# Six of eight row blocks on the split-precision path, one shared row buffer for the first layer norm, and start-up loads spread over two DMA queues

A Trainium2 kernel in raw Bass, reviewed for correctness before it was run.

## The reference

~~~python
import numpy as np
import jax
import jax.numpy as jnp
def _softmax(x, axis=-1):
    return jax.nn.softmax(x, axis=axis)
def _gelu(x):
    return jax.nn.gelu(x, approximate=True)
def _silu(x):
    return jax.nn.silu(x)
def _sigmoid(x):
    return jax.nn.sigmoid(x)
def _layernorm(x, axis=-1, eps=1e-05):
    m = jnp.mean(x, axis=axis, keepdims=True)
    v = jnp.var(x, axis=axis, keepdims=True)
    return (x - m) / jnp.sqrt(v + eps)
def _scatter_add(tgt, idx, src, axis=0):
    return tgt.at[idx].add(src)
def _segment_sum(src, seg, n):
    return jax.ops.segment_sum(src, seg, n)
kernel_name = 'mk_adj_resnorm_d2_adj_r2_c0c3eb'
def setup_inputs(seed: int=0):
    np.random.seed(seed)
    _w = jnp.asarray
    def _rec_inputs():
        import jax
        import jax.numpy as jnp
        _gk = jax.random.key(seed)
        x = -8.776e-05 + 1 * jax.random.normal(jax.random.fold_in(_gk, 1), (4096, 128), jnp.float32)
        _a = jax.random.bernoulli(jax.random.fold_in(_gk, 2), 0.000976562, (4096, 4096))
        _a = jnp.logical_or(_a, jnp.eye(4096, dtype=bool))
        _af = _a.astype(jnp.float32)
        _af = _af * jax.random.uniform(jax.random.fold_in(_gk, 3), (4096, 4096), jnp.float32, 0.05, 1)
        adj = _af
        return (x, adj)
    x, adj = _rec_inputs()
    def _L0_gnn_setup():
        import jax, jax.numpy as jnp
        import numpy as np
        N = 10000
        D = 128
        F = 128
        K = F // 8
        key = jax.random.key(seed)
        k1, k2, k3, k4, k5 = jax.random.split(key, 5)
        h = jax.random.normal(k1, (N, D), dtype=jnp.float32)
        adj = jax.random.uniform(k2, (N, N), dtype=jnp.float32)
        W1 = jax.random.normal(k3, (D, K), dtype=jnp.float32) * 0.05
        W2 = jax.random.normal(k4, (K, D, F), dtype=jnp.float32) * 0.05
        b = jax.random.normal(k5, (K, F), dtype=jnp.float32) * 0.05
        return {'h': h, 'adj': adj, 'W1': W1, 'W2': W2, 'b': b}
    _L0_gnn_all = _L0_gnn_setup()
    _L0_gnn_in = {k: v for k, v in _L0_gnn_all.items() if k in ('W1', 'W2', 'b')}
    del _L0_gnn_all
    def _L1_gnn_setup():
        import jax, jax.numpy as jnp
        import numpy as np
        N = 4096
        D = 128
        CUTOFF = 1.0
        MU = 1.0
        SIGMA = 0.5
        def sensitivity(r, mu, sigma):
            return jnp.exp(-(1.0 / r - 1.0 / mu) ** 2 / (2.0 * sigma * sigma))
        key = jax.random.key(seed)
        k_z, k_d, k_w = jax.random.split(key, 3)
        z = jax.random.normal(k_z, (N, D), dtype=jnp.float32)
        dist_matrix = jax.random.uniform(k_d, (N, N), dtype=jnp.float32) * 2.0 + 0.05
        W = jax.random.normal(k_w, (D, D), dtype=jnp.float32)
        B = jnp.zeros((D,), dtype=jnp.float32)
        return {'z': z, 'dist_matrix': dist_matrix, 'W': W, 'B': B}
    _L1_gnn_all = _L1_gnn_setup()
    _L1_gnn_in = {k: v for k, v in _L1_gnn_all.items() if k in ('W', 'B')}
    del _L1_gnn_all
    return {'x': x, 'adj': adj, 'L0_gnn_W1': _L0_gnn_in['W1'], 'L0_gnn_W2': _L0_gnn_in['W2'], 'L0_gnn_b': _L0_gnn_in['b'], 'L1_gnn_W': _L1_gnn_in['W'], 'L1_gnn_B': _L1_gnn_in['B']}
def reference(x, adj, L0_gnn_W1, L0_gnn_W2, L0_gnn_b, L1_gnn_W, L1_gnn_B):
    import jax
    import jax.numpy as jnp
    def _L0_gnn_ref(h, adj, W1, W2, b):
        import jax, jax.numpy as jnp
        import numpy as np
        N = 10000
        D = 128
        F = 128
        K = F // 8
        node = h @ W1
        hw = jnp.einsum('nc,kcf->nkf', h, W2)
        x = jnp.einsum('nk,nkf->nf', node, hw)
        x = adj @ x
        x = x + node @ b
        return jax.nn.relu(x)
    def _L1_gnn_ref(z, dist_matrix, W, B):
        import jax, jax.numpy as jnp
        import numpy as np
        N = 4096
        D = 128
        CUTOFF = 1.0
        MU = 1.0
        SIGMA = 0.5
        def sensitivity(r, mu, sigma):
            return jnp.exp(-(1.0 / r - 1.0 / mu) ** 2 / (2.0 * sigma * sigma))
        msg = z @ W + B
        sens = sensitivity(dist_matrix, MU, SIGMA)
        weights = jnp.where(dist_matrix < CUTOFF, sens, 0.0)
        return weights @ msg
    x = _layernorm(x + _L0_gnn_ref(x, adj, L0_gnn_W1, L0_gnn_W2, L0_gnn_b), axis=-1)
    x = _layernorm(x + _L1_gnn_ref(x, adj, L1_gnn_W, L1_gnn_B), axis=-1)
    return x
_drawn_inputs = setup_inputs
def setup_inputs(seed=0):
    import zlib
    import numpy as np
    out = dict(_drawn_inputs(seed))
    spreads = {'L1_gnn_B': (0.0, 0.592)}
    factors = {}
    for name, (base, spread) in spreads.items():
        noise = np.random.default_rng([zlib.crc32(name.encode()), seed]).standard_normal(out[name].shape)
        drawn = base * np.exp(spread * noise) if base else spread * noise
        out[name] = jnp.asarray(drawn.astype(out[name].dtype))
    for name, factor in factors.items():
        out[name] = (out[name] * factor).astype(out[name].dtype)
    return out
~~~

## The kernel before

This version passed the check below.

~~~python
from contextlib import ExitStack
import concourse.bass as bass
from concourse import mybir
F32 = mybir.dt.float32
F32R = mybir.dt.float32r
ALU = mybir.AluOpType
ACT = mybir.ActivationFunctionType
P = 128
CH = 4
BW = CH * P
EPS = 1e-5
TINY = 2.0 ** -60
ROW_RING = 4
WT_RING = 8
LATE_SLOTS = 2
L1_BANKS = 4
HW_BANKS = (4, 2)
COL_LAG = 12
SPLIT = (1, 3, 5, 7)
SPLIT_LEAD = 2
DVE_SQUARED = (1, 3, 5, 6, 7)
def at_least(engine, semaphore, count):
    if count > 0:
        engine.wait_ge(semaphore, count)
def block_of(tensor, index):
    return tensor[:, bass.ds(index * BW, BW)]
def flat(tile):
    return tile.rearrange("p c n -> p (c n)")
def gnn_kernel(nc, adjT, xT, W1, W1T, W2, b0, W, B, outT):
    NB = adjT.shape[0]
    K = W1.shape[1]
    D = xT.shape[0]
    N = NB * BW
    KG = CH
    QUARTERS = K // KG
    HALF = CH // 2
    GROUPS = HALF * QUARTERS
    STEPS = HALF * K
    FOLDS = HALF * (K.bit_length() - 1)
    TILES = NB * NB
    assert D == P and xT.shape[1] == N and HALF == 2 and NB == WT_RING
    def mask_step(m):
        return exp_step(m) - 1
    def exp_step(m):
        return 2 * m + 1 if m < 6 else m + COL_LAG - 5
    def is_split(i):
        return i % NB in SPLIT
    def splits_before(i):
        return (i // NB) * len(SPLIT) + len([g for g in SPLIT if g < i % NB])
    def split_tile(n):
        return (n // len(SPLIT)) * NB + SPLIT[n % len(SPLIT)]
    def on_dve(m):
        return m % NB in DVE_SQUARED
    def on_dve_before(m):
        return (m // NB) * len(DVE_SQUARED) + len([g for g in DVE_SQUARED if g < m % NB])
    def on_act_before(m):
        return m - on_dve_before(m)
    STEP_COUNT = TILES + COL_LAG + 1
    masks_at = {}
    exps_at = {}
    for m in range(TILES):
        masks_at.setdefault(mask_step(m), []).append(m)
        exps_at.setdefault(exp_step(m), []).append(m)
    with ExitStack() as ctx:
        def sb(name, shape, dt=F32, stack=ctx):
            return stack.enter_context(nc.sbuf_tensor(name, shape, dt))
        def psum(name, shape, stack=ctx):
            return stack.enter_context(nc.psum_tensor(name, shape, F32))
        def sem(name):
            return ctx.enter_context(nc.semaphore(name))
        x0 = sb("x0", [P, NB * CH, P])
        if SPLIT:
            x0_hi = sb("x0_hi", [P, len(SPLIT) * CH, P], F32R)
            x0_lo = sb("x0_lo", [P, len(SPLIT) * CH, P], F32R)
        sumT = sb("sumT", [P, N])
        row_in = [sb(f"row_in_{s}", [P, CH, BW]) for s in range(ROW_RING)]
        wt = [sb(f"wt_{s}", [P, CH, BW]) for s in range(WT_RING - LATE_SLOTS)]
        x_row = sb("x_row", [P, 2, BW])
        W_sb = sb("W_sb", [P, P])
        W1_sb = sb("W1_sb", [P, K])
        W1T_sb = sb("W1T_sb", [K, P])
        b0_sb = sb("b0_sb", [K, P])
        W1b = sb("W1b", [P, P])
        B_sb = sb("B_sb", [P, CH, P])
        mean_w = sb("mean_w", [P, P])
        centre_w = sb("centre_w", [P, P])
        with ExitStack() as first:
            node = sb("node", [P, 2, CH, K], F32, first)
            x_in = sb("x_in", [P, 2, BW], F32, first)
            x_hi = sb("x_hi", [P, 2, BW], F32R, first)
            x_lo = sb("x_lo", [P, 2, BW], F32R, first)
            part_acc = sb("part_acc", [P, HALF, P], F32, first)
            W2_in = sb("W2_in", [P, K, P], F32, first)
            W2_hi = sb("W2_hi", [P, K, P], F32R, first)
            W2_lo = sb("W2_lo", [P, K, P], F32R, first)
            prods = sb("prods", [P, HALF, K, P], F32, first)
        wt += [sb(f"wt_{s}", [P, CH, BW]) for s in range(WT_RING - LATE_SLOTS, WT_RING)]
        if SPLIT:
            adj_hi = [sb(f"adj_hi_{s}", [P, CH, BW], F32R) for s in range(2)]
            adj_lo = [sb(f"adj_lo_{s}", [P, CH, BW], F32R) for s in range(2)]
        y = sb("y", [P, BW])
        sq = sb("sq", [P, 2, BW])
        rstd = sb("rstd", [P, 2, BW])
        x1T = sb("x1T", [P, BW])
        msg = sb("msg", [P, 2, CH, P])
        acc_ps = psum("acc_ps", [P, 2, BW])
        node_ps = [acc_ps[:, s, 0:CH * K] for s in range(2)]
        with ExitStack() as first:
            hw_ps = [psum(f"hw_ps_{half}", [P, banks, KG, P], first) for half, banks in enumerate(HW_BANKS)]
        l1_ps = psum("l1_ps", [P, L1_BANKS, BW])
        yc_ps = psum("yc_ps", [P, BW])
        var_ps = psum("var_ps", [P, BW])
        w1b_ps = var_ps[:, 0:P]
        msg_ps = var_ps.rearrange("p (c f) -> p c f", f=P)
        var2_ps = [yc_ps, var_ps]
        const_in = sem("const_in")
        w1_in = sem("w1_in")
        w2_in = [sem(f"w2_in_{q}") for q in range(QUARTERS)]
        x_in_sem = [sem(f"x_in_{s}") for s in range(2)]
        x_row_in = [sem(f"x_row_in_{s}") for s in range(2)]
        row_tile_in = [sem(f"row_tile_in_{s}") for s in range(ROW_RING)]
        wt_in = [sem(f"wt_in_{s}") for s in range(WT_RING)]
        mean_w_filled = sem("mean_w_filled")
        centre_w_filled = sem("centre_w_filled")
        sum_cleared = sem("sum_cleared")
        w1b_made = sem("w1b_made")
        w1b_copied = sem("w1b_copied")
        w2_hi_made = sem("w2_hi_made")
        w2_lo_made = sem("w2_lo_made")
        x_hi_made = sem("x_hi_made")
        x_lo_made = sem("x_lo_made")
        node_made = sem("node_made")
        node_copied = sem("node_copied")
        hw_made = [sem(f"hw_made_{h}") for h in range(2)]
        prods_made = sem("prods_made")
        fold_step = sem("fold_step")
        sum_step = sem("sum_step")
        x0_hi_made = sem("x0_hi_made")
        x0_lo_made = sem("x0_lo_made")
        adj_hi_made = sem("adj_hi_made")
        adj_lo_made = sem("adj_lo_made")
        row_tile_done = sem("row_tile_done")
        acc_done = sem("acc_done")
        y_made = sem("y_made")
        yc_made = sem("yc_made")
        sq_made = sem("sq_made")
        var_made = sem("var_made")
        ln_var_made = sem("ln_var_made")
        rstd_made = sem("rstd_made")
        x1_made = sem("x1_made")
        x1_added = sem("x1_added")
        msg_made = sem("msg_made")
        msg_copied = sem("msg_copied")
        mask_made = sem("mask_made")
        ln_made = sem("ln_made")
        inv_made = sem("inv_made")
        dve_square_made = sem("dve_square_made")
        act_square_made = sem("act_square_made")
        wts_made = sem("wts_made")
        col_tile_done = sem("col_tile_done")
        sum_added = sem("sum_added")
        yc2_made = sem("yc2_made")
        sq2_made = sem("sq2_made")
        var2_made = sem("var2_made")
        ln_var2_made = sem("ln_var2_made")
        rstd2_made = sem("rstd2_made")
        out_made = sem("out_made")
        out_stored = sem("out_stored")
        CONSTS = 4 * 16
        block = ctx.enter_context(nc.Block())
        @block.sync
        def _(sp):
            def load_row_tile(i):
                before = i - ROW_RING
                if before >= 0 and is_split(before):
                    sp.wait_ge(adj_lo_made, splits_before(before) + 1)
                elif before >= 0:
                    sp.wait_ge(row_tile_done, before + 1)
                sp.dma_start(row_in[i % ROW_RING][:, :, :], adjT[i // NB, i % NB]).then_inc(row_tile_in[i % ROW_RING], 16)
            def load_wt(t):
                at_least(sp, col_tile_done, t - WT_RING + 1)
                sp.dma_start(wt[t % WT_RING][:, :, :], adjT[t % NB, t // NB]).then_inc(wt_in[t % WT_RING], 16)
            def load_x_row(r):
                at_least(sp, y_made, r - 1)
                sp.dma_start(x_row[:, r % 2, :], block_of(xT, r)).then_inc(x_row_in[r % 2], 16)
            def load_x(g):
                at_least(sp, x_lo_made, g - 1)
                at_least(sp, node_made, g - 1)
                sp.dma_start(x_in[:, g % 2, :], block_of(xT, g)).then_inc(x_in_sem[g % 2], 16)
            def load_W2(q):
                ks = slice(q * KG, (q + 1) * KG)
                sp.dma_start(W2_in[:, ks, :], W2[ks].rearrange("k c f -> c k f")).then_inc(w2_in[q], 16)
            load_x(0)
            load_W2(0)
            sp.dma_start(W1_sb[:, :], W1).then_inc(w1_in, 16)
            for q in range(1, QUARTERS):
                load_W2(q)
            load_x(1)
            sp.dma_start(W1T_sb[:, :], W1T).then_inc(const_in, 16)
            sp.dma_start(b0_sb[:, :], b0).then_inc(const_in, 16)
            sp.dma_start(W_sb[:, :], W).then_inc(const_in, 16)
            sp.dma_start(B_sb[:, :, :], B).then_inc(const_in, 16)
            load_x_row(0)
            for g in (2, 3):
                load_x(g)
            for i in range(ROW_RING):
                load_row_tile(i)
            for t in range(WT_RING - LATE_SLOTS):
                load_wt(t)
            for g in range(4, NB):
                load_x(g)
            sp.wait_ge(sum_step, NB * STEPS)
            sp.wait_ge(fold_step, NB * FOLDS)
            for t in range(WT_RING - LATE_SLOTS, WT_RING):
                load_wt(t)
            for i in range(TILES + COL_LAG):
                if i % NB == 1 and i // NB + 1 < NB:
                    load_x_row(i // NB + 1)
                if i + ROW_RING < TILES:
                    load_row_tile(i + ROW_RING)
                t = i - COL_LAG
                if t >= 0 and t + WT_RING < TILES:
                    load_wt(t + WT_RING)
            for j in range(NB):
                sp.wait_ge(out_made, j + 1)
                sp.dma_start(block_of(outT, j), block_of(sumT, j)).then_inc(out_stored, 16)
            sp.wait_ge(out_stored, 16 * NB)
        @block.tensor
        def _(pe):
            def node_product(g):
                s = g % 2
                pe.wait_ge(x_in_sem[s], 16 * (g // 2 + 1))
                at_least(pe, node_copied, g - 1)
                for c in range(CH):
                    mm = pe.matmul(node_ps[s][:, c * K:(c + 1) * K], x_in[:, s, c * P:(c + 1) * P], W1_sb[:, :],
                                   start=True, stop=True)
                mm.then_inc(node_made, 1)
            def hidden(g):
                s = g % 2
                pe.wait_ge(x_lo_made, g + 1)
                for n in range(GROUPS):
                    for half in range(2):
                        banks = HW_BANKS[half]
                        if half == 0:
                            c, q = n % 2, n // 2
                            at_least(pe, sum_step, g * STEPS + (n - banks) // 2 * 2 * KG + 2 * KG)
                        else:
                            c, q = HALF + n // QUARTERS, n % QUARTERS
                            at_least(pe, prods_made, g * GROUPS + n + 1 - banks)
                        if g == 0:
                            pe.wait_ge(w2_lo_made, q + 1)
                        out = hw_ps[half][:, n % banks, :, :]
                        nodes = slice(c * P, (c + 1) * P)
                        ks = slice(q * KG, (q + 1) * KG)
                        pe.matmul(out, x_hi[:, s, nodes], W2_hi[:, ks, :], start=True, stop=False)
                        pe.matmul(out, x_hi[:, s, nodes], W2_lo[:, ks, :], start=False, stop=False)
                        pe.matmul(out, x_lo[:, s, nodes], W2_hi[:, ks, :], start=False,
                                  stop=True).then_inc(hw_made[half], 1)
                    if n == GROUPS // 2 - 1 and g + 1 < NB:
                        node_product(g + 1)
            def row_tile(i):
                r, g = i // NB, i % NB
                acc = acc_ps[:, r % 2, :]
                if g == 0:
                    at_least(pe, y_made, r - 1)
                if is_split(i):
                    n = splits_before(i)
                    if r == 0:
                        pe.wait_ge(x0_lo_made, n + 1)
                    pe.wait_ge(adj_lo_made, n + 1)
                    hi, lo = adj_hi[n % 2], adj_lo[n % 2]
                    for c in range(CH):
                        k = SPLIT.index(g) * CH + c
                        pe.matmul(acc, x0_hi[:, k, :], hi[:, c, :], start=(g == 0 and c == 0), stop=False)
                        pe.matmul(acc, x0_hi[:, k, :], lo[:, c, :], start=False, stop=False)
                        mm = pe.matmul(acc, x0_lo[:, k, :], hi[:, c, :], start=False, stop=False)
                else:
                    if r == 0:
                        pe.wait_ge(sum_step, (g + 1) * STEPS)
                        pe.wait_ge(fold_step, (g + 1) * FOLDS)
                    pe.wait_ge(row_tile_in[i % ROW_RING], 16 * (i // ROW_RING + 1))
                    for c in range(CH):
                        mm = pe.matmul(acc, x0[:, g * CH + c, :], row_in[i % ROW_RING][:, c, :],
                                       start=(g == 0 and c == 0), stop=False)
                mm.then_inc(row_tile_done, 1)
            def node_bias(r):
                pe.wait_ge(x_row_in[r % 2], 16 * (r // 2 + 1))
                if r == 0:
                    pe.wait_ge(w1b_copied, 1)
                pe.matmul(acc_ps[:, r % 2, :], W1b[:, :], x_row[:, r % 2, :], start=False, stop=True).then_inc(acc_done, 1)
            def centre(r):
                pe.wait_ge(y_made, r + 1)
                if r == 0:
                    pe.wait_ge(centre_w_filled, 2)
                pe.matmul(yc_ps[:, :], centre_w[:, :], y[:, :], start=True, stop=True).then_inc(yc_made, 1)
            def variance(r):
                pe.wait_ge(sq_made, r + 1)
                at_least(pe, msg_copied, r)
                pe.matmul(var_ps[:, :], mean_w[:, :], sq[:, 0, :], start=True, stop=True).then_inc(var_made, 1)
            def messages(r):
                pe.wait_ge(x1_made, r + 1)
                pe.wait_ge(ln_var_made, r + 1)
                for c in range(CH):
                    mm = pe.matmul(msg_ps[:, c, :], x1T[:, c * P:(c + 1) * P], W_sb[:, :], start=True, stop=True)
                mm.then_inc(msg_made, 1)
            def col_tile(t):
                c, j = t // NB, t % NB
                if j == 0:
                    pe.wait_ge(msg_copied, c + 1)
                at_least(pe, sum_added, t - L1_BANKS + 1)
                pe.wait_ge(wts_made, t + 1)
                for k in range(CH):
                    mm = pe.matmul(l1_ps[:, t % L1_BANKS, :], msg[:, c % 2, k, :], wt[t % WT_RING][:, k, :],
                                   start=(k == 0), stop=(k == CH - 1))
                mm.then_inc(col_tile_done, 1)
            def centre2(j):
                pe.wait_ge(sum_added, TILES - NB + j + 1)
                at_least(pe, out_made, j - 1)
                pe.matmul(acc_ps[:, j % 2, :], centre_w[:, :], block_of(sumT, j), start=True,
                          stop=True).then_inc(yc2_made, 1)
            def variance2(j):
                pe.wait_ge(sq2_made, j + 1)
                at_least(pe, ln_var2_made, j - 1)
                pe.matmul(var2_ps[j % 2][:, :], mean_w[:, :], sq[:, j % 2, :], start=True,
                          stop=True).then_inc(var2_made, 1)
            pe.wait_ge(w1_in, 16)
            node_product(0)
            for g in range(NB):
                hidden(g)
            pe.wait_ge(const_in, CONSTS)
            pe.wait_ge(sum_step, NB * STEPS)
            pe.wait_ge(prods_made, NB * GROUPS)
            pe.matmul(w1b_ps, W1T_sb[:, :], b0_sb[:, :], start=True, stop=True).then_inc(w1b_made, 1)
            pe.wait_ge(mean_w_filled, 1)
            for i in range(STEP_COUNT + 2):
                r, g = i // NB, i % NB
                if i < TILES:
                    row_tile(i)
                    if g == NB - 1:
                        node_bias(r)
                if g == 0 and 1 <= r <= NB:
                    centre(r - 1)
                if g == 3 and 1 <= r <= NB:
                    messages(r - 1)
                t = i - COL_LAG
                if 0 <= t < TILES:
                    col_tile(t)
                if g == 1 and 1 <= r <= NB:
                    variance(r - 1)
                j = t - (TILES - NB)
                if 0 <= j - 1 < NB:
                    centre2(j - 1)
                if 0 <= j - 2 < NB:
                    variance2(j - 2)
        @block.scalar
        def _(act):
            def copy_node(g):
                s = g % 2
                act.wait_ge(node_made, g + 1)
                at_least(act, sum_step, (g - 1) * STEPS)
                at_least(act, prods_made, (g - 1) * GROUPS)
                act.activation(node[:, s, :, :], node_ps[s].rearrange("p (c k) -> p c k", k=K),
                               ACT.Copy).then_inc(node_copied, 1)
            def first_stage(g):
                s = g % 2
                act.wait_ge(node_copied, g + 1)
                for n in range(GROUPS):
                    c2, q = n // QUARTERS, n % QUARTERS
                    act.wait_ge(hw_made[1], g * GROUPS + n + 1)
                    if q == 0:
                        at_least(act, fold_step, (g - 1) * FOLDS + (c2 + 1) * FOLDS // HALF)
                    for kk in range(KG):
                        k = q * KG + kk
                        op = act.activation(prods[:, c2, k, :], hw_ps[1][:, n % HW_BANKS[1], kk, :], ACT.Copy,
                                            scale=node[:, s, HALF + c2, k:k + 1])
                    op.then_inc(prods_made, 1)
                    if n == GROUPS - 3 and g + 1 < NB:
                        copy_node(g + 1)
            def take_ln(t):
                w = wt[t % WT_RING]
                act.wait_ge(mask_made, t + 1)
                act.activation(w[:, :, :], w[:, :, :], ACT.Ln, bias=TINY).then_inc(ln_made, 1)
            def take_inverse(t):
                w = wt[t % WT_RING]
                act.wait_ge(ln_made, t + 1)
                act.activation(w[:, :, :], w[:, :, :], ACT.Exp, scale=-1.0).then_inc(inv_made, 1)
            def take_square(t):
                w = wt[t % WT_RING]
                act.wait_ge(inv_made, t + 1)
                act.activation(w[:, :, :], w[:, :, :], ACT.Square, bias=-1.0).then_inc(act_square_made, 1)
            def take_exp(t):
                w = wt[t % WT_RING]
                if on_dve(t):
                    act.wait_ge(dve_square_made, on_dve_before(t) + 1)
                    act.activation(w[:, :, :], w[:, :, :], ACT.Exp, bias=-2.0, scale=-2.0).then_inc(wts_made, 1)
                else:
                    act.wait_ge(act_square_made, on_act_before(t) + 1)
                    act.activation(w[:, :, :], w[:, :, :], ACT.Exp, scale=-2.0).then_inc(wts_made, 1)
            def square(r):
                act.wait_ge(yc_made, r + 1)
                at_least(act, var_made, r)
                act.activation(sq[:, 0, :], yc_ps[:, :], ACT.Square).then_inc(sq_made, 1)
            def inverse_root(r):
                act.wait_ge(var_made, r + 1)
                at_least(act, x1_made, r)
                act.activation(rstd[:, 0, :], var_ps[:, :], ACT.Ln, bias=EPS).then_inc(ln_var_made, 1)
                act.wait_ge(ln_var_made, r + 1)
                act.activation(rstd[:, 0, :], rstd[:, 0, :], ACT.Exp, scale=-0.5).then_inc(rstd_made, 1)
            def square2(j):
                act.wait_ge(yc2_made, j + 1)
                at_least(act, var2_made, j - 1)
                act.activation(sq[:, j % 2, :], acc_ps[:, j % 2, :], ACT.Square).then_inc(sq2_made, 1)
            def inverse_root2(j):
                act.wait_ge(var2_made, j + 1)
                at_least(act, out_made, j - 1)
                act.activation(rstd[:, j % 2, :], var2_ps[j % 2][:, :], ACT.Ln, bias=EPS).then_inc(ln_var2_made, 1)
                act.wait_ge(ln_var2_made, j + 1)
                act.activation(rstd[:, j % 2, :], rstd[:, j % 2, :], ACT.Exp, scale=-0.5).then_inc(rstd2_made, 1)
            act.preload_act_table_set("natural_log_exp_and_others")
            copy_node(0)
            for g in range(NB):
                first_stage(g)
            left = []
            for i in range(STEP_COUNT + 2):
                r, g = i // NB, i % NB
                if g == 1 and 1 <= r <= NB:
                    square(r - 1)
                if g == 2 and 1 <= r <= NB:
                    inverse_root(r - 1)
                for t in exps_at.get(i, []):
                    take_ln(t)
                    take_inverse(t)
                for t in left:
                    take_exp(t)
                left = []
                for t in exps_at.get(i, []):
                    if on_dve(t):
                        left.append(t)
                    else:
                        take_square(t)
                        take_exp(t)
                j = i - COL_LAG - (TILES - NB)
                if 0 <= j - 2 < NB:
                    inverse_root2(j - 2)
                if 0 <= j - 1 < NB:
                    square2(j - 1)
        @block.vector
        def _(dve):
            def round_x(g):
                s = g % 2
                dve.wait_ge(x_in_sem[s], 16 * (g // 2 + 1))
                for half in range(2):
                    at_least(dve, hw_made[half], (g - 1) * GROUPS)
                dve.tensor_copy(x_hi[:, s, :], x_in[:, s, :]).then_inc(x_hi_made, 1)
                dve.wait_ge(x_hi_made, g + 1)
                dve.tensor_tensor(x_lo[:, s, :], x_in[:, s, :], x_hi[:, s, :], ALU.subtract).then_inc(x_lo_made, 1)
            def sum_over_k(g):
                s = g % 2
                dve.wait_ge(node_copied, g + 1)
                for q in range(QUARTERS):
                    dve.wait_ge(hw_made[0], g * GROUPS + 2 * q + 2)
                    for kk in range(KG):
                        for c in range(HALF):
                            k = q * KG + kk
                            acc = part_acc[:, c, :]
                            hw = hw_ps[0][:, (2 * q + c) % HW_BANKS[0], kk, :]
                            scale = node[:, s, c, k:k + 1]
                            at_least(dve, sum_step, g * STEPS + 2 * k + c - 1)
                            if k == 0:
                                dve.tensor_scalar(acc, hw, scale, None, ALU.mult).then_inc(sum_step, 1)
                            else:
                                out = x0[:, g * CH + c, :] if k == K - 1 else acc
                                dve.scalar_tensor_tensor(out=out, in0=hw, scalar=scale, in1=acc, op0=ALU.mult,
                                                         op1=ALU.add).then_inc(sum_step, 1)
                    if q == 1 and g + 1 < NB:
                        round_x(g + 1)
            def split_x0(g):
                n = SPLIT.index(g)
                mine = slice(n * CH, (n + 1) * CH)
                whole = slice(g * CH, (g + 1) * CH)
                dve.wait_ge(sum_step, (g + 1) * STEPS)
                dve.wait_ge(fold_step, (g + 1) * FOLDS)
                dve.tensor_copy(x0_hi[:, mine, :], x0[:, whole, :]).then_inc(x0_hi_made, 1)
                dve.wait_ge(x0_hi_made, n + 1)
                dve.tensor_tensor(x0_lo[:, mine, :], x0[:, whole, :], x0_hi[:, mine, :],
                                  ALU.subtract).then_inc(x0_lo_made, 1)
            def split_row_tile(i):
                n = splits_before(i)
                hi, lo = adj_hi[n % 2], adj_lo[n % 2]
                whole = row_in[i % ROW_RING]
                dve.wait_ge(row_tile_in[i % ROW_RING], 16 * (i // ROW_RING + 1))
                if n >= 2:
                    dve.wait_ge(row_tile_done, split_tile(n - 2) + 1)
                dve.tensor_copy(flat(hi[:, :, :]), flat(whole[:, :, :])).then_inc(adj_hi_made, 1)
                dve.wait_ge(adj_hi_made, n + 1)
                dve.tensor_tensor(flat(lo[:, :, :]), flat(whole[:, :, :]), flat(hi[:, :, :]),
                                  ALU.subtract).then_inc(adj_lo_made, 1)
            def mask(t):
                w = flat(wt[t % WT_RING][:, :, :])
                dve.wait_ge(wt_in[t % WT_RING], 16 * (t // WT_RING + 1))
                dve.scalar_tensor_tensor(out=w, in0=w, scalar=1.0, in1=w, op0=ALU.is_lt,
                                         op1=ALU.mult).then_inc(mask_made, 1)
            def take_square(t):
                w = flat(wt[t % WT_RING][:, :, :])
                dve.wait_ge(inv_made, t + 1)
                dve.scalar_tensor_tensor(out=w, in0=w, scalar=2.0, in1=w, op0=ALU.subtract,
                                         op1=ALU.mult).then_inc(dve_square_made, 1)
            def residual(r):
                dve.wait_ge(acc_done, r + 1)
                at_least(dve, yc_made, r)
                dve.scalar_tensor_tensor(out=y[:, :], in0=acc_ps[:, r % 2, :], scalar=0.0, in1=x_row[:, r % 2, :],
                                         op0=ALU.max, op1=ALU.add).then_inc(y_made, 1)
            def scale_row(r):
                dve.wait_ge(rstd_made, r + 1)
                at_least(dve, msg_made, r)
                dve.tensor_tensor(x1T[:, :], yc_ps[:, :], rstd[:, 0, :], ALU.mult).then_inc(x1_made, 1)
            def add_row(r):
                dve.wait_ge(x1_made, r + 1)
                if r == 0:
                    dve.wait_ge(sum_cleared, 1)
                at_least(dve, sum_added, (r - 1) * NB + r + 1 if r + (r - 1) * NB <= NB * r - 3 else (r - 2) * NB + r + 1)
                dve.tensor_tensor(block_of(sumT, r), block_of(sumT, r), x1T[:, :], ALU.add).then_inc(x1_added, 1)
            def copy_messages(r):
                dve.wait_ge(msg_made, r + 1)
                at_least(dve, col_tile_done, (r - 1) * NB)
                dve.tensor_tensor(msg[:, r % 2, :, :], msg_ps[:, :, :], B_sb[:, :, :], ALU.add).then_inc(msg_copied, 1)
            def add_part(t):
                j = t % NB
                dve.wait_ge(col_tile_done, t + 1)
                at_least(dve, sum_added, t - NB + 1)
                if NB * (j + 1) + 2 < t + COL_LAG + 1:
                    dve.wait_ge(x1_added, j + 1)
                dve.tensor_tensor(block_of(sumT, j), l1_ps[:, t % L1_BANKS, :], block_of(sumT, j),
                                  ALU.add).then_inc(sum_added, 1)
            def split_W2(q):
                ks = slice(q * KG, (q + 1) * KG)
                dve.wait_ge(w2_in[q], 16)
                dve.tensor_copy(W2_hi[:, ks, :], W2_in[:, ks, :]).then_inc(w2_hi_made, 1)
                dve.wait_ge(w2_hi_made, q + 1)
                dve.tensor_tensor(W2_lo[:, ks, :], W2_in[:, ks, :], W2_hi[:, ks, :],
                                  ALU.subtract).then_inc(w2_lo_made, 1)
            def finish(j):
                dve.wait_ge(rstd2_made, j + 1)
                dve.tensor_tensor(block_of(sumT, j), acc_ps[:, j % 2, :], rstd[:, j % 2, :],
                                  ALU.mult).then_inc(out_made, 1)
            round_x(0)
            for q in range(QUARTERS):
                split_W2(q)
            for g in range(NB):
                sum_over_k(g)
                if g - 1 in SPLIT:
                    split_x0(g - 1)
            for half in range(2):
                dve.wait_ge(hw_made[half], NB * GROUPS)
            dve.wait_ge(fold_step, NB * FOLDS)
            for i in range(SPLIT_LEAD):
                if is_split(i):
                    split_row_tile(i)
            if NB - 1 in SPLIT:
                split_x0(NB - 1)
            dve.wait_ge(w1b_made, 1)
            dve.tensor_copy(W1b[:, :], w1b_ps).then_inc(w1b_copied, 1)
            for i in range(STEP_COUNT + 4):
                r, g = i // NB, i % NB
                if g == 0 and 1 <= r <= NB:
                    residual(r - 1)
                if g == 4 and 1 <= r <= NB:
                    copy_messages(r - 1)
                if 0 <= i - COL_LAG - 1 < TILES:
                    add_part(i - COL_LAG - 1)
                if i + SPLIT_LEAD < TILES and is_split(i + SPLIT_LEAD):
                    split_row_tile(i + SPLIT_LEAD)
                for t in masks_at.get(i, []):
                    mask(t)
                if g == 2 and 1 <= r <= NB:
                    scale_row(r - 1)
                    add_row(r - 1)
                for t in exps_at.get(i, []):
                    if on_dve(t):
                        take_square(t)
                j = i - COL_LAG - (TILES - NB) - 3
                if 0 <= j < NB:
                    finish(j)
        @block.gpsimd
        def _(pool):
            def fold(g):
                step = g * FOLDS
                for c2 in range(HALF):
                    pool.wait_ge(prods_made, g * GROUPS + (c2 + 1) * QUARTERS)
                    left = K // 2
                    while left:
                        out = x0[:, bass.ds(g * CH + HALF + c2, 1), :] if left == 1 else prods[:, c2, 0:left, :]
                        if left < K // 2:
                            pool.wait_ge(fold_step, step)
                        pool.tensor_tensor(out, prods[:, c2, 0:left, :], prods[:, c2, left:2 * left, :],
                                           ALU.add).then_inc(fold_step, 1)
                        step = step + 1
                        left //= 2
            pool.memset(mean_w[:, :], 1.0 / D).then_inc(mean_w_filled, 1)
            pool.memset(centre_w[:, :], -1.0 / D).then_inc(centre_w_filled, 1)
            pool.wait_ge(centre_w_filled, 1)
            pool.affine_select(out=centre_w[:, :], in_=centre_w[:, :], pattern=[[-1, P]], compare_op=ALU.not_equal,
                               fill=1.0 - 1.0 / D, base=0, channel_multiplier=1).then_inc(centre_w_filled, 1)
            pool.memset(sumT[:, :], 0.0).then_inc(sum_cleared, 1)
            for g in range(NB):
                fold(g)
def kernel(x, adj, L0_gnn_W1, L0_gnn_W2, L0_gnn_b, L1_gnn_W, L1_gnn_B):
    import numpy as np
    import concourse.bacc as bacc
    from concourse.bass_utils import run_bass_kernel_spmd
    x, adj, W1, W2, b0, W, B = (np.asarray(a) for a in (x, adj, L0_gnn_W1, L0_gnn_W2, L0_gnn_b, L1_gnn_W, L1_gnn_B))
    n, d = x.shape
    blocks = n // BW
    adjT = adj.reshape(blocks, BW, blocks, CH, P).transpose(0, 2, 4, 3, 1)
    arrays = {
        "adjT": adjT, "xT": x.T, "W1": W1, "W1T": W1.T, "W2": W2, "b0": b0, "W": W,
        "B": np.broadcast_to(B, (P, CH, d)),
    }
    arrays = {f"{name}_dram": np.ascontiguousarray(a) for name, a in arrays.items()}
    nc = bacc.Bacc("TRN2", target_bir_lowering=False, num_devices=1)
    args = [nc.dram_tensor(name, a.shape, mybir.dt.from_np(a.dtype), kind="ExternalInput").ap()
            for name, a in arrays.items()]
    outT = nc.dram_tensor("outT_dram", (d, n), F32, kind="ExternalOutput").ap()
    gnn_kernel(nc, *args, outT)
    result = run_bass_kernel_spmd(nc, [arrays], core_ids=[0])
    return np.ascontiguousarray(result.results[0]["outT_dram"].T)
~~~

## The change

More adjacency blocks go through the three-matmul high/low path instead of the full fp32 matmul: six per row rather than four. To pay for the extra split work on the vector engine, one of its squares moves to the scalar engine. The normalised row `x1T` takes over the storage of `y`, which frees the SBUF that the larger `x0_hi` and `x0_lo` need. W1 and the first quarter of W2 are issued from the scalar engine's queue, so that the first matmuls can start earlier.

~~~diff
--- before.py
+++ after.py
@@ -15,11 +15,11 @@
 LATE_SLOTS = 2
 L1_BANKS = 4
 HW_BANKS = (4, 2)
 COL_LAG = 12
-SPLIT = (1, 3, 5, 7)
+SPLIT = (1, 2, 3, 5, 6, 7)
 SPLIT_LEAD = 2
-DVE_SQUARED = (1, 3, 5, 6, 7)
+DVE_SQUARED = (1, 3, 5, 7)
 def at_least(engine, semaphore, count):
     if count > 0:
         engine.wait_ge(semaphore, count)
 def block_of(tensor, index):
@@ -100,9 +100,9 @@
             adj_lo = [sb(f"adj_lo_{s}", [P, CH, BW], F32R) for s in range(2)]
         y = sb("y", [P, BW])
         sq = sb("sq", [P, 2, BW])
         rstd = sb("rstd", [P, 2, BW])
-        x1T = sb("x1T", [P, BW])
+        x1T = y
         msg = sb("msg", [P, 2, CH, P])
         acc_ps = psum("acc_ps", [P, 2, BW])
         node_ps = [acc_ps[:, s, 0:CH * K] for s in range(2)]
         with ExitStack() as first:
@@ -167,8 +167,11 @@
         out_made = sem("out_made")
         out_stored = sem("out_stored")
         CONSTS = 4 * 16
         block = ctx.enter_context(nc.Block())
+        def load_W2(queue, q):
+            ks = slice(q * KG, (q + 1) * KG)
+            queue.dma_start(W2_in[:, ks, :], W2[ks].rearrange("k c f -> c k f")).then_inc(w2_in[q], 16)
         @block.sync
         def _(sp):
             def load_row_tile(i):
                 before = i - ROW_RING
@@ -186,16 +189,11 @@
             def load_x(g):
                 at_least(sp, x_lo_made, g - 1)
                 at_least(sp, node_made, g - 1)
                 sp.dma_start(x_in[:, g % 2, :], block_of(xT, g)).then_inc(x_in_sem[g % 2], 16)
-            def load_W2(q):
-                ks = slice(q * KG, (q + 1) * KG)
-                sp.dma_start(W2_in[:, ks, :], W2[ks].rearrange("k c f -> c k f")).then_inc(w2_in[q], 16)
             load_x(0)
-            load_W2(0)
-            sp.dma_start(W1_sb[:, :], W1).then_inc(w1_in, 16)
             for q in range(1, QUARTERS):
-                load_W2(q)
+                load_W2(sp, q)
             load_x(1)
             sp.dma_start(W1T_sb[:, :], W1T).then_inc(const_in, 16)
             sp.dma_start(b0_sb[:, :], b0).then_inc(const_in, 16)
             sp.dma_start(W_sb[:, :], W).then_inc(const_in, 16)
@@ -415,8 +413,10 @@
                 at_least(act, out_made, j - 1)
                 act.activation(rstd[:, j % 2, :], var2_ps[j % 2][:, :], ACT.Ln, bias=EPS).then_inc(ln_var2_made, 1)
                 act.wait_ge(ln_var2_made, j + 1)
                 act.activation(rstd[:, j % 2, :], rstd[:, j % 2, :], ACT.Exp, scale=-0.5).then_inc(rstd2_made, 1)
+            act.dma_start(W1_sb[:, :], W1).then_inc(w1_in, 16)
+            load_W2(act, 0)
             act.preload_act_table_set("natural_log_exp_and_others")
             copy_node(0)
             for g in range(NB):
                 first_stage(g)
@@ -506,14 +506,15 @@
                 dve.scalar_tensor_tensor(out=w, in0=w, scalar=2.0, in1=w, op0=ALU.subtract,
                                          op1=ALU.mult).then_inc(dve_square_made, 1)
             def residual(r):
                 dve.wait_ge(acc_done, r + 1)
-                at_least(dve, yc_made, r)
+                at_least(dve, msg_made, r)
+                at_least(dve, x1_added, r)
                 dve.scalar_tensor_tensor(out=y[:, :], in0=acc_ps[:, r % 2, :], scalar=0.0, in1=x_row[:, r % 2, :],
                                          op0=ALU.max, op1=ALU.add).then_inc(y_made, 1)
             def scale_row(r):
                 dve.wait_ge(rstd_made, r + 1)
-                at_least(dve, msg_made, r)
+                dve.wait_ge(yc_made, r + 1)
                 dve.tensor_tensor(x1T[:, :], yc_ps[:, :], rstd[:, 0, :], ALU.mult).then_inc(x1_made, 1)
             def add_row(r):
                 dve.wait_ge(x1_made, r + 1)
                 if r == 0:
~~~

## The check

The check is the build for the chip, then a run in the instruction-level simulator with its race detector on. The run must end, and the outputs must be finite and agree with the reference within bounds. The ways it can end:

A. it passes
B. a data race: two accesses to the same memory (SBUF, PSUM or DRAM) that nothing orders, a PSUM bank conflict among them
C. a semaphore race: a wait that different increments can meet, or an increment or clear that is not ordered with a wait and can change what the wait sees
D. deadlock or hang: instructions wait on each other for ever, whether the build finds the cycle, the simulator stops, or the run times out
E. NaN or inf turns up in an output or on the way
F. wrong values: finite, but they differ from the reference by more than the check allows
G. a read of memory that was never written or still holds another tile's data, or an access out of bounds
H. the build refuses the kernel: no space, an operand or instruction that the hardware rules do not allow, or a check of the builder such as low-precision accumulation
I. the chip stops the program with an error

## The review, before the run

**SBUF space.** This place deserves the least trust.
- With NB = 8 and K = 16, the lasting tensors take 148,544 B per partition. `x0_hi` and `x0_lo` are now 12,288 B each.
- The `first` group adds 54,784 B, which makes 203,328 B.
- After it is released, two `wt` slots, four `adj` tiles, `y`, `sq`, `rstd` and `msg` add 63,488 B, which makes 212,032 B.
- The Trainium skill's SBUF page gives about 208 KiB usable, or 212,992 B. That leaves 960 B. A separate `x1T` would have overflowed, so the aliasing is what makes it fit. Small constants should fit in the rest.

**Overlap with the first stage.** Only `msg` moves, by 2 KiB, to offset 58 KiB past the start of the `first` group, which ends at 53.5 KiB. `y` still lies over `prods`, and the vector engine has waited `fold_step, NB * FOLDS`.

**`x1T = y`.** Write-after-read pairs of accesses:
- `residual(r)` overwrites x1 of row r-1. Its readers are `messages(r-1)`, covered by `at_least(dve, msg_made, r)`, and `add_row(r-1)`, covered by `at_least(dve, x1_added, r)`.
- The dropped `yc_made` wait in `residual` is covered, because `scale_row(r-1)` has already waited `yc_made` for r on the same engine.
- `scale_row(r)` overwrites `y` while `centre(r)` may read it. The new `dve.wait_ge(yc_made, r + 1)` closes that.
- `scale_row` loses its `msg_made` wait, but `residual(r)` made the same wait earlier.
- `yc_ps` is rewritten by `centre(r)` after `y_made`. That follows `scale_row(r-1)` through `x1_made` and `add_row`.

**Split ring.** There are two `adj_hi`/`adj_lo` slots, and `splits_before` and `split_tile` both use `len(SPLIT)` = 6.
- Vector step i splits tile i+2 after `row_tile_done >= split_tile(n - 2) + 1`.
- For targets g = 1, 2, 5, 6 that is tile i-1. For g = 3 and 7 it is tile i, the tightest case.
- At i%8 = 1, tensor step i-1 holds `centre`, which needs `residual` from vector step i-1.
- At i%8 = 5, tensor step i-1 may hold a `col_tile` with j = 0. It needs `copy_messages` from vector step i-1.
- Both are already issued, so there is no cycle. `adj_lo` of tile i itself comes from vector step i-2.

**Row ring.** `load_row_tile(i+4)` waits `adj_lo_made` of tile i if it is split, otherwise `row_tile_done`. Blocks 0 and 4 remain unsplit. `start` is set only at g = 0, c = 0, so the accumulation group still opens on an unsplit tile.

**`split_x0`.** It runs for g = 1, 2, 3, 5, 6 and then 7, which matches `SPLIT.index`. Its wait on fold g needs tensor, scalar and pool work of round g. None of that waits for later vector work.

**DVE_SQUARED.** The counts use `len(DVE_SQUARED)` = 4 throughout, and `on_act_before` is the complement. `left` is drained before the same step's own exp, so `wts_made` rises in tile order. The last tile, 63, is squared on the vector engine at step 70 and its exp runs at 71, inside the loop. A masked zero gives about 2^60, whose square is finite in fp32, and exp returns 0 on either route.

**Start-up loads.** `w1_in` and `w2_in[0]` each still get one increment of 16, now from the scalar queue. `load_W2` is defined before both users. The sync queue loads quarters 1 to 3, so none is loaded twice or missed.

**Numerics.** The added blocks use the same hi·hi + hi·lo + lo·hi form that already passed for four blocks.

Chances: A 0.87, B 0.03, C 0.01, D 0.03, E 0.005, F 0.015, G 0.005, H 0.03, I 0.005.

Forecast: A

## The result

The version passed the check. It also gave the right result on a Trainium2 chip.

## An earlier try

An earlier version of this change was refused by the build:

~~~text
AssertionError: ran out of SBUF while allocating tensor msg (dt.float32[128, 2, 4, 128]); need 4096B, have 2848B (base=226496, top=229344)
  line 624, in kernel: gnn_kernel(nc, *args, outT)
  line 105, in gnn_kernel: msg = sb("msg", [P, 2, CH, P])
  line 66, in sb: return stack.enter_context(nc.sbuf_tensor(name, shape, dt))
~~~

From that version to this one:

~~~diff
--- before.py
+++ after.py
@@ -101,7 +101,7 @@
         y = sb("y", [P, BW])
         sq = sb("sq", [P, 2, BW])
         rstd = sb("rstd", [P, 2, BW])
-        x1T = sb("x1T", [P, BW])
+        x1T = y
         msg = sb("msg", [P, 2, CH, P])
         acc_ps = psum("acc_ps", [P, 2, BW])
         node_ps = [acc_ps[:, s, 0:CH * K] for s in range(2)]
@@ -168,6 +168,9 @@
         out_stored = sem("out_stored")
         CONSTS = 4 * 16
         block = ctx.enter_context(nc.Block())
+        def load_W2(queue, q):
+            ks = slice(q * KG, (q + 1) * KG)
+            queue.dma_start(W2_in[:, ks, :], W2[ks].rearrange("k c f -> c k f")).then_inc(w2_in[q], 16)
         @block.sync
         def _(sp):
             def load_row_tile(i):
@@ -187,14 +190,9 @@
                 at_least(sp, x_lo_made, g - 1)
                 at_least(sp, node_made, g - 1)
                 sp.dma_start(x_in[:, g % 2, :], block_of(xT, g)).then_inc(x_in_sem[g % 2], 16)
-            def load_W2(q):
-                ks = slice(q * KG, (q + 1) * KG)
-                sp.dma_start(W2_in[:, ks, :], W2[ks].rearrange("k c f -> c k f")).then_inc(w2_in[q], 16)
             load_x(0)
-            load_W2(0)
-            sp.dma_start(W1_sb[:, :], W1).then_inc(w1_in, 16)
             for q in range(1, QUARTERS):
-                load_W2(q)
+                load_W2(sp, q)
             load_x(1)
             sp.dma_start(W1T_sb[:, :], W1T).then_inc(const_in, 16)
             sp.dma_start(b0_sb[:, :], b0).then_inc(const_in, 16)
@@ -416,6 +414,8 @@
                 act.activation(rstd[:, j % 2, :], var2_ps[j % 2][:, :], ACT.Ln, bias=EPS).then_inc(ln_var2_made, 1)
                 act.wait_ge(ln_var2_made, j + 1)
                 act.activation(rstd[:, j % 2, :], rstd[:, j % 2, :], ACT.Exp, scale=-0.5).then_inc(rstd2_made, 1)
+            act.dma_start(W1_sb[:, :], W1).then_inc(w1_in, 16)
+            load_W2(act, 0)
             act.preload_act_table_set("natural_log_exp_and_others")
             copy_node(0)
             for g in range(NB):
@@ -507,12 +507,13 @@
                                          op1=ALU.mult).then_inc(dve_square_made, 1)
             def residual(r):
                 dve.wait_ge(acc_done, r + 1)
-                at_least(dve, yc_made, r)
+                at_least(dve, msg_made, r)
+                at_least(dve, x1_added, r)
                 dve.scalar_tensor_tensor(out=y[:, :], in0=acc_ps[:, r % 2, :], scalar=0.0, in1=x_row[:, r % 2, :],
                                          op0=ALU.max, op1=ALU.add).then_inc(y_made, 1)
             def scale_row(r):
                 dve.wait_ge(rstd_made, r + 1)
-                at_least(dve, msg_made, r)
+                dve.wait_ge(yc_made, r + 1)
                 dve.tensor_tensor(x1T[:, :], yc_ps[:, :], rstd[:, 0, :], ALU.mult).then_inc(x1_made, 1)
             def add_row(r):
                 dve.wait_ge(x1_made, r + 1)
~~~

## Which parts matter

Each of these was run through the same check:

- the change without its part at lines 190 to 197 (from `def load_W2(q):`) of the kernel before: failed with a data race ("RaceCondition: Single-core race (core 0) / WRITE(W2_in) without proper synchronization with prior op WRITE(W2_in) that updates w2_in_0 to 16, but this WRITE only waited on w2_in_0 >= 0. Both are SDMA packets (numbered per (queue, engine) ring, over the whole run, in the order their producers registered them): prior is packets on HWDGE queue of SP (qSPDynamicHW) engines 0,1,2,3,4,5,6,7,8,9,10,11,12,13,14,15 (#1 on engine 0); current is packets on HWDGE queue of Activation (qActDynamicHW) engines 0,1,2,3,4,5,6,7,8,9,10,11,12,13,14,15 (#1 on engine 0): diff")
- the change without its part at lines 419 to 419 (from `act.preload_act_table_set("natural_log_exp_and_others")`) of the kernel before: deadlocked ("DeadlockException: Deadlock detected! / simulate(): machine quiescent with 26 timeline(s) still parked — deadlock: /   core 0 I-2201: parked on SemWait { wait: SyncWait { sync_type: semaphore, id: 131, ant_name: Some("node_made"), wait_mode: sem_ge_imm, wait_value: Some(1), wait_reg: None }, receive_overhead_ns: 8 }")

## Why

The version holds because six split blocks, with the other tensors as they are, do not fit beside a separate `x1T` but fit with `x1T = y`, and every pair of accesses to the shared row that includes a write is ordered by a semaphore wait.

**Space.** The earlier try already had six split blocks but a separate `x1T`. The build refused it at `msg`: "need 4096B, have 2848B (base=226496, top=229344)". It was 1,248 B short. `x0_hi` and `x0_lo` had each grown from 8,192 B to 12,288 B. Dropping the 2,048 B `x1T` puts `msg` at 224,448 and its end at 228,544, which leaves 800 B. Any further tensor above 800 B at that point would be refused again (not run).

**One row for `y` and `x1T`.**
- Write of x1 over `y`: `scale_row(r)` must follow the read by `centre(r)`. The line is `dve.wait_ge(yc_made, r + 1)`. The chain `yc_made`, `sq_made`, `var_made`, `rstd_made` already implies it, through `square`, `variance` and `inverse_root`.
- Write of `y` over x1: `residual(r)` must follow `messages(r-1)` and `add_row(r-1)`. The lines are `at_least(dve, msg_made, r)` and `at_least(dve, x1_added, r)`. The first repeats a wait that `copy_messages(r-1)` makes at step 8r+4, before `residual(r)` at step 8(r+1). The second is not always repeated elsewhere. For r = 4, `residual` stands at step 40 ahead of `add_part(27)`, which is the first `add_part` to wait for `x1_added` at 4.
- The old `yc_made` wait in `residual` may go, because `scale_row(r-1)` has made it on the same engine.

Keeping the old waits with the new alias would leave no `x1_added` wait between `add_row(r-1)` and `residual(r)` for such rows. No run leaves these waits out, so it is not settled which of them the race detector would demand.

**Start-up loads.** Two runs decide this place. With the sync queue's old part kept, quarter 0 of W2 is loaded from both queues. The detector reports "WRITE(W2_in) without proper synchronization with prior op WRITE(W2_in) that updates w2_in_0 to 16". The prior write is on SP's queue and the current one on Activation's.

With the scalar queue's part left out, nothing loads W1 or quarter 0. In the tensor block, `pe.wait_ge(w1_in, 16)` stands before `node_product(0)`, which holds the first increment of `node_made`. In the scalar block, `copy_node(0)` comes first after the table preload and waits for that increment. So the scalar engine waits for the tensor engine, which waits for a load that no engine issues. The message shows a wait for `node_made` to reach 1 still parked; the rest of the chain is read from the code.

In the passing version both loads stand before `copy_node(0)` on the scalar engine. Each increments its own semaphore once by 16.

**Split ring.** With two slots, the wait `row_tile_done, split_tile(n - 2) + 1` has tightened. For four blocks it named tile i-2 at vector step i. For six it names tile i-1, or tile i where the target is g = 3 or 7. Tile i still runs, because its own `adj_lo` was made at vector step i-2 (for i = 1, before the loop), and what the tensor engine needs before it comes from vector steps up to i-1. No run varies `SPLIT_LEAD` or the slot count.

**Values.** The squares moved to the scalar engine keep `wts_made` in tile order, since `left` is drained before the step's own exp. The added blocks use the three-product form that was already in use. The pass shows the result is within bounds; the size of the error is not shown.

## On a chip

The result states that this version also gave the right result on a Trainium2 chip, so agreement there is shown, though how many runs were made and how fast they were is not. The Trainium skill's VectorE page reports that back-to-back instructions on that engine can read stale data without a semaphore, and `add_row` keeps such a wait in `dve.wait_ge(x1_made, r + 1)`.

## The review in hindsight

The forecast was right, and the step that decided it was the SBUF tally. It said "A separate `x1T` would have overflowed, so the aliasing is what makes it fit", which the earlier try's build message confirms.

Its margin was slightly off. It counted 960 B left and added "Small constants should fit in the rest" without counting them. The message implies 800 B: the base is 16,512 B above the tensors' own sum, so 128 B beyond a 16 KiB reserve, and the top is 32 B below 224 KiB. What those bytes hold is not shown.

The line "none is loaded twice or missed" named exactly the two ways in which the left-out parts failed.

In the aliasing section it credits the new `msg_made` and `yc_made` waits with closing the hazards. The first repeats a wait in `copy_messages`, and the second follows from `rstd_made`. The conclusion stands, but it did not separate the waits that carry weight from those that repeat an order already in place.

## What to carry to other kernels

When split copies grow, sum the bytes per partition to the end of the allocation order, since here 1,248 B decided between a refused build and a pass. When two tensors are merged into one buffer, list every reader of each old value and find the wait that orders the other's next write behind it. When a load moves to another queue, check that it is issued exactly once and, on the engine that issues it, ahead of the first wait that depends on it: issued twice it was a data race, and not issued it was a deadlock.
